# A change to a kernel

A Trainium2 kernel in Tile for eight cores. Each change is traced through the code before it is run; then its result is given, and at the end why.

## The inputs

From the reference program:

~~~python
kernel_name = 'mk_conv_preact_d2_conv_nchw384_ef7619'
~~~

The reference program's inputs, by name, type and shape, before any split over the cores:

~~~text
x: bfloat16 [8, 384, 32, 32]
L0_conv_ln_w: bfloat16 [384]
L0_conv_ln_b: bfloat16 [384]
L0_conv_in_proj_w: bfloat16 [1536, 384]
L0_conv_conv_w: bfloat16 [768, 3]
L0_conv_conv_b: bfloat16 [768]
L0_conv_x_proj_w: bfloat16 [56, 768]
L0_conv_dt_proj_w: bfloat16 [768, 24]
L0_conv_dt_proj_b: bfloat16 [768]
L0_conv_A_log: bfloat16 [768, 16]
L0_conv_D: bfloat16 [768]
L0_conv_out_proj_w: bfloat16 [384, 768]
L0_conv_mlp_w1: bfloat16 [1536, 384]
L0_conv_mlp_b1: bfloat16 [1536]
L0_conv_mlp_w2: bfloat16 [384, 1536]
L0_conv_mlp_b2: bfloat16 [384]
L1_conv_gate_w: bfloat16 [384, 4]
L1_conv_gate_b: bfloat16 [4]
L1_conv_w1: bfloat16 [4, 384, 384]
L1_conv_b1: bfloat16 [4, 384]
L1_conv_w2: bfloat16 [4, 384, 384]
L1_conv_b2: bfloat16 [4, 384]
~~~

## The kernel

This version passes the check below. Parts that the changes do not touch are left out, as marked.

~~~python
from contextlib import ExitStack
import ml_dtypes
import numpy as np
import concourse.bass as bass
from concourse import mybir
from concourse.libnrt import PhysicalAddress, get_dma_mask_from_physical, logical_to_physical_core_id
F32 = mybir.dt.float32
BF = mybir.dt.bfloat16
AF = mybir.ActivationFunctionType
ALU = mybir.AluOpType
AX = mybir.AxisListType
ET = mybir.EngineType
P = 128
CT = 3
DB = 6
NS = 16
HT = 12
L = 1024
TC = 512
NB = TC // P
SEGS = ((0, 0, 512), (1, 0, 256), (1, 256, 256))
def input_shard_spec():
    return {"x": (("core_a", "core_b", "hbm"), None, None, None)}
def kernel(tc, ins, outs):
    nc = tc.nc
    out = outs[0]
    with ExitStack() as es:
        es.enter_context(nc.allow_low_precision(reason="bf16 operands"))
        es.enter_context(nc.allow_non_contiguous_dma(reason="small parameter loads"))
        K = Kern(tc, ins, out, es)
        with tc.manual_schedule(engines={ET.PE, ET.Activation, ET.DVE, ET.Pool, ET.SP}):
            K.run()
class Kern:
    ZR = NB * NS * P
    def __init__(self, tc, ins, out, es):
        self.tc, self.nc, self.ins, self.out, self.es = tc, tc.nc, ins, out, es
        self.cp = es.enter_context(tc.tile_pool(name="cp", bufs=1))
        self.ps = es.enter_context(tc.tile_pool(name="ps", bufs=1, space=bass.MemoryType.PSUM))
        self.scanning, self.phase = False, None
        self.dram = es.enter_context(tc.tile_pool(name="dr", bufs=1, space=bass.MemoryType.DRAM))
    def c(self, shape, dt, name, tag=None, bufs=1):
        return self.cp.tile(shape, dt, name=name, tag=tag or name, bufs=bufs)
    def open_banks(self, scanning):
        if self.phase is not None:
            self.phase.close()
        self.phase = self.es.enter_context(ExitStack())
        self.scanning = scanning
        self.pb = self.phase.enter_context(
            self.tc.tile_pool(name="pb%d" % int(scanning) + ("a" if self.turn is None else "b"), bufs=1,
                              space=bass.MemoryType.PSUM)
        )
        self.turn = -1
    turn = None
    def g(self, dt=F32, tag="g"):
        n = 512 if dt == F32 else 1024
        if tag == "g":
            return self.ps.tile([P, n], dt, name="psg", tag="g", bufs=3)
        if tag == "y":
            return self.pb.tile([P, n], dt, name="psy", tag="y", bufs=1)
        if self.scanning:
            return self.pb.tile([P, 2 * n], dt, name="psb", tag="b", bufs=2)
        return self.pb.tile([P, n], dt, name="psb", tag="b", bufs=4)
    def nb(self):
        self.turn = (self.turn + 1) % 7
        return self.g(tag="gb"[self.turn % 2] if self.turn < 6 else "b")
    def act(self, out, in_, func, bias=0.0, scale=1.0):
        return self.nc.scalar.activation(out, in_, func, bias=bias, scale=scale)
    def warm(self, n):
        ps = self.nb()
        for _ in range(n):
            self.nc.tensor.matmul(
                ps[:].rearrange("p (a b) -> p a b", a=4), lhsT=self.ones[:],
                rhs=self.ones[:].unsqueeze(1).to_broadcast([P, 4, P]), start=True, stop=True,
            )
    def run(self):
        self.open_banks(False)
        self.load()
        self.params()
        sc, sh = self.groupnorm1()
        self.layernorm0(sc, sh)
        self.first_chunk(sc, sh)
        self.open_banks(True)
        self.scan_all()
        self.open_banks(False)
        self.tail()
    def load(self):
        nc, ins = self.nc, self.ins
        self.xt = self.c([P, CT, L], BF, "xt")
        xv = ins["x"][0].rearrange("(k p) h w -> p k (h w)", p=P)
        for k in range(CT):
            (nc.sync, nc.scalar, nc.sync)[k].dma_start(out=self.xt[:, k, :], in_=xv[:, k, :])
        nc.scalar.preload_act_table_set("natural_log_exp_and_others")
        grp = (np.arange(384)[:, None] // 12 == np.arange(384)[None, :] // 12)
        gt = nc.inline_tensor(np.ascontiguousarray(grp.astype(ml_dtypes.bfloat16)), name="grpmat")
        self.gmat = self.c([P, CT, 384], BF, "gmat")
        nc.scalar.dma_start(out=self.gmat[:], in_=gt[:, :].rearrange("(k p) c -> p k c", p=P))
        self.w_in = self.c([P, CT, HT * P], BF, "w_in", tag="w_in")
        wi = ins["L0_conv_in_proj_w"]
        nc.sync.dma_start_transpose(self.w_in[:, :, 0:DB * P], wi[0:DB * P, :])
        self.rows = self.c([64, P], BF, "rows")
        r = 0
        self.vec_at = {}
        for name, n in (
            ("L0_conv_ln_w", 3), ("L0_conv_ln_b", 3), ("L0_conv_conv_b", 6), ("L0_conv_dt_proj_b", 6),
            ("L0_conv_D", 6), ("L0_conv_mlp_b1", 12), ("L0_conv_mlp_b2", 3), ("L1_conv_b1", 12),
        ):
            src = ins[name]
            if len(src.shape) == 2:
                src = src.rearrange("e (k p) -> (e k) p", p=P)
            else:
                src = src.rearrange("(k p) -> k p", p=P)
            nc.sync.dma_start(out=self.rows[r:r + n, :], in_=src)
# ... lines 113 to 115 left out
        self.cw = self.c([P, DB, 3], BF, "cw")
        nc.gpsimd.dma_start(out=self.cw[:], in_=ins["L0_conv_conv_w"].rearrange("(j p) k -> p j k", p=P))
        self.nat_x = self.c([56, DB * P], BF, "nat_x", tag="hid", bufs=2)
        nc.gpsimd.dma_start(out=self.nat_x[:], in_=ins["L0_conv_x_proj_w"][:, :])
        self.nat_dt = self.c([P, DB, 24], BF, "nat_dt")
        nc.gpsimd.dma_start(out=self.nat_dt[:], in_=ins["L0_conv_dt_proj_w"].rearrange("(j p) r -> p j r", p=P))
        self.alog = self.c([P, DB, NS], BF, "alog")
        nc.gpsimd.dma_start(out=self.alog[:], in_=ins["L0_conv_A_log"].rearrange("(j p) n -> p j n", p=P))
        nc.sync.dma_start_transpose(self.w_in[:, :, DB * P:], wi[DB * P:, :])
    def late_loads(self):
        nc, ins = self.nc, self.ins
# ... lines 127 to 133 left out
        def small():
            nc.sync.dma_start(out=self.gw[:], in_=ins["L1_conv_gate_w"].rearrange("(k p) e -> p k e", p=P))
            nc.sync.dma_start(out=self.gb[:], in_=ins["L1_conv_gate_b"].rearrange("(a e) -> a e", a=1))
            nc.sync.dma_start(out=self.b2[:], in_=ins["L1_conv_b2"][:, :])
# ... lines 138 to 142 left out
    def zero_diag(self):
        nc = self.nc
        self.zd = self.dram.tile([P * (self.ZR + 1)], BF, name="zd")
        z = self.c([P, 2048], BF, "zeros", tag="hid", bufs=2)
        nc.gpsimd.memset(z[:], 0.0)
        full = self.zd[0:P * self.ZR].rearrange("(t b r) -> t b r", t=P, b=NB)
        nc.sync.dma_start(out=full, in_=z[:].unsqueeze(1).to_broadcast([P, NB, 2048]))
    def put_diag(self, half=0):
        diag = self.zd[:].rearrange("(t r) -> t r", r=self.ZR + 1)[:, 0:self.ZR]
        diag = diag.rearrange("t (m q) -> t m q", q=P)[:, half * 32:, 0]
        self.nc.sync.dma_start(out=diag, in_=self.bt[:, half:, :, :].rearrange("p h t n -> p (h t n)"))
    def get_diag(self, ch, half, parts=1):
        dg = self.c([P, NB, 8, P], BF, "dg", tag="dg", bufs=3)
        src = self.zd[0:P * self.ZR].rearrange("(t h b n q) -> t h b n q", t=P, h=2, b=NB, n=8)
        self.diag[ch, half] = dg
        m = NB // parts
        return [
            lambda i=i: self.nc.sync.dma_start(
                out=dg[:, i * m:(i + 1) * m, :, :], in_=src[:, half, i * m:(i + 1) * m, :, :]
            )
            for i in range(parts)
        ]
    def get_c(self, ch, half, parts=1):
        cb = self.c([P, 8, TC], BF, "cb", tag="cb", bufs=3)
        self.Cb[ch, half] = cb
        m = 8 // parts
        return [
            lambda i=i: self.nc.sync.dma_start(
                out=cb[:, i * m:(i + 1) * m, :],
                in_=self.cd[ch][half * 8 + i * m:half * 8 + (i + 1) * m, :].partition_broadcast(P),
            )
            for i in range(parts)
        ]
    def load_e1(self):
        self.w_e1 = self.c([P, CT, HT * P], BF, "w_e1", tag="w_in")
        self.nc.sync.dma_start_transpose(self.w_e1[:], self.ins["L1_conv_w1"].rearrange("e d c -> (e d) c"))
    def params(self):
        nc = self.nc
        self.ones = self.c([P, P], BF, "ones")
        nc.gpsimd.memset(self.ones[:], 1.0)
        self.ident = self.c([P, P], BF, "ident")
        nc.gpsimd.affine_select(
            self.ident[:], self.ones[:], pattern=[[1, P]], compare_op=ALU.is_equal, fill=0.0,
            base=0, channel_multiplier=-1,
        )
        self.inv_c = self.c([P, P], BF, "inv_c")
        nc.gpsimd.memset(self.inv_c[:], 1.0 / P)
        self.eps = self.c([P, 1], F32, "eps")
        nc.gpsimd.memset(self.eps[:], 1e-5)
        self.w_x = self.c([P, DB, 64], BF, "w_x")
        nc.gpsimd.memset(self.w_x[:], 0.0)
        self.xtail = self.c([P, DB, 2], BF, "xtail")
        nc.gpsimd.memset(self.xtail[:], 0.0)
        self.st2 = self.c([P, CT, 4, 6], F32, "st2")
        self.e0 = self.c([P, DB, 2, NS], F32, "e0")
# ... lines 198 to 201 left out
        for t in self.dA:
            nc.gpsimd.memset(t[:, :, 0:1], 0.0)
        self.zero_diag()
        self.warm(8)
        self.st1 = self.c([P, CT, 2, 6], F32, "st1")
        for k in range(CT):
            for h in range(2):
                nc.vector.bn_stats(self.st1[:, k, h, :], self.xt[:, k, h * 512:(h + 1) * 512])
    def params2(self):
        nc = self.nc
        pv = self.g(BF)
        nc.tensor.transpose(pv[:, 0:self.nrows], self.rows[0:self.nrows, :], self.ident[0:self.nrows, 0:self.nrows])
        self.vec = self.c([P, 64], F32, "vec")
        nc.vector.tensor_copy(self.vec[:, 0:self.nrows], pv[:, 0:self.nrows])
        def col(name):
            r = self.vec_at[name]
            return lambda k: self.vec[:, r + k:r + k + 1]
        self.v = {n: col(n) for n in self.vec_at}
    def params3(self):
# ... lines 221 to 232 left out
        self.A = self.c([P, DB, NS], F32, "A")
        self.act(self.A[:], self.alog[:], AF.Exp)
        nc.gpsimd.tensor_scalar(self.A[:], self.A[:], -1.0, None, op0=ALU.mult)
        self.dconv = self.c([P, DB, 3, P], BF, "dconv", tag="dconv")
        cwf = self.c([P, DB, 3], F32, "cwf")
        nc.gpsimd.tensor_copy(cwf[:], self.cw[:])
        nc.gpsimd.affine_select(
            self.dconv[:].rearrange("p j k q -> p (j k) q"),
            cwf[:].rearrange("p j k -> p (j k)").unsqueeze(2).to_broadcast([P, DB * 3, P]),
# ... lines 242 to 244 left out
        rD = self.vec_at["L0_conv_D"]
        nc.gpsimd.affine_select(
            self.dskip[:], self.vec[:, rD:rD + DB].unsqueeze(2).to_broadcast([P, DB, P]),
            pattern=[[0, DB], [1, P]], compare_op=ALU.is_equal, fill=0.0, base=0, channel_multiplier=-1,
        )
    def gn_affine(self, stats, nm):
# ... lines 251 to 261 left out
        for ko in range(CT):
            ks = [(k, i) for k in range(CT) if abs(k - ko) <= 1 for i in range(2)]
            for i, (k, part) in enumerate(ks):
                nc.tensor.matmul(
                    pg[:, ko * 2:ko * 2 + 2], lhsT=self.gmat[:, k, ko * P:(ko + 1) * P], rhs=mh[:, k, part, :],
                    start=(i == 0), stop=(i == len(ks) - 1),
                )
        gm = self.c([P, CT, 2], F32, nm + "gm")
        nc.vector.tensor_scalar(
            gm[:], pg[:, 0:CT * 2].rearrange("p (k s) -> p k s", s=2), 1.0 / 12.0, None, op0=ALU.mult
        )
        nc.vector.tensor_tensor(sq[:], gm[:, :, 0:1], gm[:, :, 0:1], op=ALU.mult)
# ... lines 274 to 276 left out
        sc = self.c([P, CT], F32, nm + "sc")
        self.act(sc[:], var[:], AF.Ln)
        self.act(sc[:], sc[:], AF.Exp, scale=-0.5)
        sh = self.c([P, CT], F32, nm + "sh")
        nc.vector.scalar_tensor_tensor(
# ... lines 282 to 284 left out
    def groupnorm1(self):
        r = self.gn_affine(self.st1, "g1")
        self.xn = self.c([P, CT, L], BF, "xn")
        return r
    def ln_norm(self, h, sc, sh):
        self.ln_scale(h, sc, sh)
        return self.ln_mean(h)
    def ln_scale(self, h, sc, sh):
        s = slice(h * 512, (h + 1) * 512)
        for k in range(CT):
            self.nc.vector.tensor_scalar(
                self.xn[:, k, s], self.xt[:, k, s], sc[:, k:k + 1], sh[:, k:k + 1], op0=ALU.mult, op1=ALU.add
            )
    def ln_mean(self, h):
        s = slice(h * 512, (h + 1) * 512)
        pm = self.g(tag="y")
        for k in range(CT):
            self.nc.tensor.matmul(pm[:], lhsT=self.inv_c[:], rhs=self.xn[:, k, s], start=(k == 0), stop=(k == 2))
        return pm
    def ln_center(self, h, k, pm, sq, pool):
# ... lines 305 to 308 left out
        )
        if pool is None:
            pass
        elif pool:
            self.nc.gpsimd.tensor_tensor(sq[k], d[:], d[:], op=ALU.mult)
        else:
            self.act(sq[k], d[:], AF.Square)
        return d
    def ln_var(self, sq, tag="y"):
        pe = self.g(tag=tag)
        for k in range(CT):
            self.nc.tensor.matmul(pe[:], lhsT=self.inv_c[:], rhs=sq[k], start=(k == 0), stop=(k == 2))
        return pe
    def ln_rstd(self, pe, v=None):
        if v is None:
            v = self.c([P, 512], F32, "lnv", tag="hid", bufs=2)[:]
        self.act(v, pe[:], AF.Ln, bias=self.eps[:], scale=1.0 / 3.0)
        rs = self.c([P, 512], BF, "lnr", tag="yg", bufs=6)
        self.act(rs[:], v, AF.Exp, scale=-0.5)
        return rs
    def ln_out(self, h, ds, rs, act=False):
        s = slice(h * 512, (h + 1) * 512)
        nc = self.nc
        for k in range(CT):
            nc.vector.tensor_tensor(ds[k][:], ds[k][:], rs[:], op=ALU.mult)
            w, b = self.v["L0_conv_ln_w"](k), self.v["L0_conv_ln_b"](k)
            if act:
                self.act(self.xn[:, k, s], ds[k][:], AF.Identity, bias=b, scale=w)
            else:
                nc.vector.tensor_scalar(self.xn[:, k, s], ds[k][:], w, b, op0=ALU.mult, op1=ALU.add)
    def layernorm0(self, sc, sh):
        sq = [self.h2[0][:, 0, :], self.h2[0][:, 1, :], self.h2[1][:, 0, :]]
        self.warm(8)
        pm = self.ln_norm(0, sc, sh)
        self.warm(6)
        ds = [self.ln_center(0, k, pm, sq, False) for k in range(CT)]
        pe = self.ln_var(sq)
        self.params2()
        self.params3()
        self.warm(9)
        rs = self.ln_rstd(pe, self.dA[4][:, 0, :])
        nc = self.nc
        nc.gpsimd.memset(self.dA[4][:, 0, 0:1], 0.0)
        self.ln_out(0, ds, rs)
    def first_chunk(self, sc, sh):
        nc = self.nc
        self.xc, self.dt, self.uT, self.diag, self.Cb, self.zs, self.cd, self.box, self.yg = ({} for _ in range(9))
        xms = []
        pss = [self.nb() for j in range(3)]
        for k in range(CT):
            for j in range(3):
# ... lines 360 to 363 left out
        for j in range(DB):
            if j < 3:
                ps = pss[j]
            else:
                ps = self.nb()
                self.mm3(ps, self.w_in, j * P, 0)
            xm = self.c([P, TC + 2], BF, "xm0", tag=("xm", "u")[j % 2], bufs=3)
            nc.gpsimd.tensor_copy(xm[:, 0:2], self.xtail[:, j, :])
            if j % 2:
                nc.vector.tensor_copy(xm[:, 2:TC + 2], ps[:])
            else:
                self.act(xm[:, 2:TC + 2], ps[:], AF.Copy)
            nc.gpsimd.tensor_copy(self.xtail[:, j, :], xm[:, TC:TC + 2])
            xms.append(xm)
        for j in range(DB):
            ps = self.nb()
            for k in range(3):
                nc.tensor.matmul(ps[:], lhsT=self.dconv[:, j, k, :], rhs=xms[j][:, k:k + TC], start=(k == 0), stop=(k == 2))
            xc = self.c([P, TC], BF, "xc", tag="xc", bufs=8)
            self.act(xc[:], ps[:], AF.Silu, bias=self.v["L0_conv_conv_b"](j))
            self.xc[0, j] = xc
        sq1 = self.c([P, CT, 512], BF, "xsq", tag="hid", bufs=2)
# ... lines 386 to 389 left out
        self.dbc_part(0, range(5, 6))
        ds1 = [self.ln_center(1, 0, pm1, sq1, None)]
        self.dbc_evac(0, nc.vector.tensor_copy)
        self.dt_part(0, 0)
        self.bt_part()
        self.dt_part(0, 1)
        self.bt_evac(nc.vector.tensor_copy, put=1)
        self.dt_evac(0, (0, 1))
        ds1 += [self.ln_center(1, k, pm1, sq1, None) for k in (1, 2)]
        cbs = self.get_c(0, 0, 2) + self.get_c(0, 1, 2)
        cbs[0]()
        dg = self.c([P, NB, 8, P], BF, "dg", tag="dg", bufs=3)
        self.diag[0, 0] = dg
        for i0 in (0, 4):
            for tb in range(NB):
                nc.gpsimd.affine_select(
                    dg[:, tb, i0:i0 + 4, :], self.bt[:, 0, tb, i0:i0 + 4].unsqueeze(2).to_broadcast([P, 4, P]),
                    pattern=[[0, 4], [1, P]], compare_op=ALU.is_equal, fill=0.0, base=0, channel_multiplier=-1,
                )
        self.u_unit(0, 0, nc.vector, pe=True)
        nc.scalar.preload_act_table_set("natural_log_exp_and_others")
        cbs[1]()
        self.get_diag(0, 1)[0]()
        self.late_c = cbs[2:]
        self.u_unit(0, 1, nc.vector)
        box = {}
        def squares():
            for k in range(CT):
                self.act(sq1[k], ds1[k][:], AF.Square)
        def var():
            box["pe"] = self.ln_var(sq1, "g")
        def rstd():
            box["rs"] = self.ln_rstd(box["pe"])
        self.ln1 = [squares, var, rstd, lambda: self.ln_out(1, ds1, box["rs"], act=True)]
    def dt_mm(self, ch, js):
        for j in js:
            self.dt_part(ch, j)
        self.dt_evac(ch, js)
    def dt_part(self, ch, j):
        ps = self.g()
        self.nc.tensor.matmul(ps[:], lhsT=self.w_dt[:, j * P:(j + 1) * P], rhs=self.dbc[0:24, :], start=True, stop=True)
        self.box["dt", j] = ps
    def dt_evac(self, ch, js):
        for j in js:
            dt = self.c([P, TC], BF, "dt", tag="dt", bufs=6)
            self.act(dt[:], self.box["dt", j][:], AF.Softplus, bias=self.v["L0_conv_dt_proj_b"](j))
            self.dt[ch, j] = dt
    def u_unit(self, ch, j, eng, pe=False):
        nc = self.nc
        u = self.c([P, TC + 2], BF, "u", tag="u", bufs=3)
        eng.tensor_tensor(u[:, 0:TC], self.dt[ch, j][:], self.xc[ch, j][:], op=ALU.mult)
        uT = self.c([P, NB, P], BF, "uT", tag="uT", bufs=6)
        if pe:
            pt = self.g(BF)
            for tb in range(NB):
                nc.tensor.transpose(pt[:, tb * P:(tb + 1) * P], u[:, tb * P:(tb + 1) * P], self.ident[:])
            nc.vector.tensor_copy(uT[:], pt[:, 0:NB * P].rearrange("p (t d) -> p t d", t=NB))
        else:
            nc.sync.dma_start_transpose(uT[:], u[:, 0:TC])
        self.uT[ch, j] = uT
    def dbc_unit(self, ch, evac):
        self.dbc_part(ch, range(DB))
        self.dbc_evac(ch, evac)
    def dbc_part(self, ch, js):
        if js[0] == 0:
            self.box["dbc"] = self.nb() if ch == 0 else self.g()
        for j in js:
            self.nc.tensor.matmul(
                self.box["dbc"][0:64, :], lhsT=self.w_x[:, j, :], rhs=self.xc[ch, j][:], start=(j == 0), stop=(j == DB - 1)
            )
    def dbc_evac(self, ch, evac):
        dbc = self.c([64, TC], BF, "dbc", tag="dbc", bufs=1)
        evac(dbc[:], self.box["dbc"][0:64, :])
        self.dbc = dbc
        cd = self.dram.tile([NS, TC], BF, name="cd%d" % ch)
        self.nc.sync.dma_start(out=cd[:, :], in_=dbc[48:64, :])
        self.cd[ch] = cd
    def bt_unit(self, ch, evac, put=0):
        self.bt_part()
        self.bt_evac(evac, put)
    def bt_part(self):
        pb = self.box["bt"] = self.g(BF)
        for tb in range(NB):
            self.nc.tensor.transpose(
                pb[:, tb * NS:(tb + 1) * NS], self.dbc[32:48, tb * P:(tb + 1) * P], self.ident[32:48, 32:48]
            )
    def bt_evac(self, evac, put=0):
        bt = self.c([P, 2, NB, 8], BF, "bt", tag="bt", bufs=1)
        evac(
            bt[:].rearrange("p h t n -> p t h n"),
            self.box["bt"][:, 0:NB * NS].rearrange("p (t h n) -> p t h n", t=NB, h=2),
        )
        self.bt = bt
        self.put_diag(put)
    def mm3(self, ps, w, col0, ch):
        for k in range(CT):
            self.nc.tensor.matmul(
                ps[:], lhsT=w[:, k, col0:col0 + P], rhs=self.xn[:, k, ch * TC:(ch + 1) * TC],
                start=(k == 0), stop=(k == CT - 1),
            )
    def z_part(self, ch, j):
        ps = self.box["z", j] = self.g()
        self.mm3(ps, self.w_in, (DB + j) * P, ch)
    def z_evac(self, ch, js):
        for j in js:
            zs = self.c([P, TC], BF, "zs", tag="zs", bufs=7)
            self.act(zs[:], self.box["z", j][:], AF.Silu)
            self.zs[ch, j] = zs
    def xm_part(self, ch, j):
        ps = self.box["xm", j] = self.g()
        self.mm3(ps, self.w_in, j * P, ch)
    def xm_evac(self, ch, js):
        for j in js:
            xm = self.c([P, TC + 2], BF, "xm", tag="xm", bufs=3)
            self.nc.gpsimd.tensor_copy(xm[:, 0:2], self.xtail[:, j, :])
            self.act(xm[:, 2:TC + 2], self.box["xm", j][:], AF.Copy)
            self.box["xms", j] = xm
    def conv_part(self, ch, j):
        ps = self.box["cv", j] = self.g()
        xm = self.box["xms", j]
        for k in range(3):
            self.nc.tensor.matmul(ps[:], lhsT=self.dconv[:, j, k, :], rhs=xm[:, k:k + TC], start=(k == 0), stop=(k == 2))
    def conv_evac(self, ch, js):
        for j in js:
            xc = self.c([P, TC], BF, "xc", tag="xc", bufs=8)
            self.act(xc[:], self.box["cv", j][:], AF.Silu, bias=self.v["L0_conv_conv_b"](j))
            self.xc[ch, j] = xc
    def plan(self):
        at, early = {}, {}
        nc = self.nc
        act_work = ("z_evac", "dt_evac", "xm_evac", "conv_evac", "dbc_evac", "bt_evac", "o_evac", "m1_evac",
                    "decay0_exp")
        def put(s, f, *a):
            if f.__name__ in act_work or f in (self.ln1[0], self.ln1[2], self.ln1[3]):
                early.setdefault(s // 2, []).append(lambda: f(*a))
            else:
                at.setdefault(s, []).append(lambda: f(*a))
        def group(s, part, evac, ch, js, lag=2, **kw):
            for i, j in enumerate(js):
                put(s + (i if lag else min(i, 1)), part, ch, j)
            put(s + len(js) - 1 + lag, evac, ch, js)
        A, B = (0, 1, 2), (3, 4, 5)
        copy = lambda o, i: self.act(o, i, AF.Copy)
        for s, u in zip((1, 4, 7, 10), self.ln1):
            put(s, u)
        put(1, self.late_c[0])
        put(3, self.late_c[1])
        for s, u in zip((12, 30, 40, 50, 66), self.late_loads()):
            put(s, u)
        group(12, self.z_part, self.z_evac, 0, A)
        for j in (2, 3, 4):
            put(17, self.dt_part, 0, j)
        put(20, self.dt_evac, 0, (2, 3, 4))
        put(20, self.dt_part, 0, 5)
        put(22, self.dt_evac, 0, (5,))
        for i, j in enumerate((2, 3, 4, 5)):
            put(22 + 3 * i, self.u_unit, 0, j, nc.gpsimd)
        group(30, self.xm_part, self.xm_evac, 1, A)
        group(35, self.z_part, self.z_evac, 0, B, 3)
        group(40, self.conv_part, self.conv_evac, 1, A, 0)
        group(46, self.xm_part, self.xm_evac, 1, B)
        group(51, self.z_part, self.z_evac, 1, A, 3)
        group(56, self.conv_part, self.conv_evac, 1, B, 0)
        put(62, self.dbc_part, 1, range(3)); put(63, self.dbc_part, 1, range(3, 6))
        put(65, self.dbc_evac, 1, copy)
        put(67, self.bt_part)
        put(68, self.bt_evac, copy)
        group(68, self.dt_part, self.dt_evac, 1, A)
        for i, j in enumerate(A):
            put(74 + 3 * i, self.u_unit, 1, j, nc.gpsimd)
            put(74 + 3 * i, self.decay0, j)
        def fetch(half, kind, i):
            if i == 0:
                self.box["f", kind] = (self.get_diag if kind == 0 else self.get_c)(1, half, 2)
            self.box["f", kind][i]()
        for s, half, kind, i in ((73, 0, 0, 0), (75, 0, 0, 1), (77, 0, 1, 0), (79, 0, 1, 1),
                                 (90, 1, 0, 0), (91, 1, 0, 1), (93, 1, 1, 0), (95, 1, 1, 1)):
            put(s, fetch, half, kind, i)
        put(82, self.decay0_exp, A)
        group(84, self.dt_part, self.dt_evac, 1, B)
        group(89, self.z_part, self.z_evac, 1, B, 3)
        for i, j in enumerate(B):
            put(90 + 3 * i, self.u_unit, 1, j, nc.gpsimd)
            put(90 + 3 * i, self.decay0, j)
        put(100, self.decay0_exp, B)
        for seg in (1, 2):
            for db in range(DB):
                put(96 + 48 * (seg - 1) + 8 * db - 7, self.inject, seg, db)
        put(99, self.load_e1)
        for k in range(CT):
            put(104 + 2 * k, self.o_part, 0, k, range(3))
            put(105 + 2 * k, self.o_part, 0, k, range(3, 6))
            put(107 + 2 * k, self.o_evac, 0, k)
        for i in range(2):
            group(112 + 12 * i, self.m1_part, self.m1_evac, 0, range(6 * i, 6 * i + 3))
            group(116 + 12 * i, self.m1_part, self.m1_evac, 0, range(6 * i + 3, 6 * i + 6), 0)
        for k in range(CT):
            for i in range(3):
                put(132 + 5 * k + i, self.m2_part, 0, k, range(4 * i, 4 * i + 4))
            put(136 + 5 * k, self.m2_fin, 0, k)
        for k in range(CT):
            put(152 + k, self.o_part, 1, k, range(6))
            put(154 + 2 * k, self.o_evac, 1, k)
        for h in range(6):
            put(161 + h // 2, self.m1_part, 1, h)
            put(164 + h // 3, self.m1_part, 1, h + 6)
        put(164, self.m1_evac, 1, range(6))
        put(166, self.m1_evac, 1, range(6, 12))
        for k in range(CT):
            for i in range(2):
                put(168 + 2 * k + i, self.m2_part, 1, k, range(6 * i, 6 * i + 6))
            put(171 + 2 * k, self.m2_fin, 1, k)
        for k in range(CT):
            put(177 + k, self.o_part, 2, k, range(3))
            put(185 + k, self.o_part, 2, k, range(3, 4))
        self.hold = {10, 20, 28, 58, 64, 82}
        return at, early
    def decay0(self, db):
        first = self.dt[1, db][:].rearrange("p (s t) -> p s t", s=2)[:, :, 0:1].to_broadcast([P, 2, NS])
        self.nc.gpsimd.tensor_tensor(
            self.e0[:, db, :, :], self.A[:, db, :].unsqueeze(1).to_broadcast([P, 2, NS]), first, op=ALU.mult
        )
    def decay0_exp(self, dbs):
        e = self.e0[:, dbs[0]:dbs[-1] + 1, :, :].rearrange("p d s n -> p (d s n)")
        self.act(e, e, AF.Exp)
    def inject(self, seg, db):
        v = self.c([P, NS], BF, "vinj", bufs=3)
        self.nc.gpsimd.tensor_tensor(v[:], self.e0[:, db, seg - 1, :], self.state[:, db, :], op=ALU.mult)
        self.vinj[seg, db] = v
    def scan_all(self):
        nc = self.nc
        groups = [(seg, db, n) for seg, (_, _, w) in enumerate(SEGS) for db in range(DB)
                  for n in range(0, NS, L // w)]
        LEAD, LAG = 4, 4
        yps, self.vinj = {}, {}
        pend = []
        at, early = self.plan()
        zeroed = {}
        def view(t, w):
            return t[:].rearrange("p a t -> p (a t)").rearrange("p (m t) -> p m t", t=w)
        def emit_exp(p):
            seg, db, n = groups[p]
            ch, off, w = SEGS[seg]
            dA = view(self.dA[p % 5], w)
            if zeroed.setdefault(p % 5, TC) != w:
                nc.vector.memset(dA[:, :, 0:1], 0.0)
                zeroed[p % 5] = w
            for i in range(L // w):
                self.act(
                    dA[:, i, 1:], self.dt[ch, db][:, off + 1:off + w], AF.Exp, scale=self.A[:, db, n + i:n + i + 1]
                )
        def side(s):
            for u in at.get(s, ()):
                u()
        def input_group(p):
            seg, db, n = groups[p]
            ch, off, w = SEGS[seg]
            pb = pbs[p] = self.g(tag="b")
# ... lines 648 to 653 left out
                        start=True, stop=(seg == 0 or tb > 0),
                    )
                if seg:
                    nc.tensor.matmul(
                        pb[:, i * w:i * w + 1], lhsT=self.ident[:], rhs=self.vinj[seg, db][:, n + i:n + i + 1],
                        start=False, stop=True,
                    )
        for p in range(LEAD):
            emit_exp(p)
        pbs, done = {}, LEAD
        input_group(0)
        for p, (seg, db, n) in enumerate(groups):
            ch, off, w = SEGS[seg]
            m = L // w
            for u in early.get(p, ()):
                u()
            while p not in self.hold and done < min(p + LEAD + 1, len(groups)):
                emit_exp(done)
                done += 1
            if p + 1 < len(groups):
                input_group(p + 1)
            pb = pbs.pop(p)
            h2 = self.h2[p % 4]
            nc.vector.tensor_tensor_scan(
                h2[:].rearrange("p a t -> p (a t)"), self.dA[p % 5][:].rearrange("p a t -> p (a t)"), pb[:],
                initial=0.0, op0=ALU.mult, op1=ALU.add,
            )
            hc = self.hc[p % 5]
            (nc.vector if p == len(groups) - 1 else nc.gpsimd).tensor_tensor(
                view(hc, w), view(h2, w), self.Cb[ch, n // 8][:, n % 8:n % 8 + m, off:off + w], op=ALU.mult
            )
            pend.append((seg, db, n, view(hc, w)))
            if seg < len(SEGS) - 1:
                nc.sync.dma_start(out=self.state[:, db, n:n + m], in_=view(h2, w)[:, :, w - 1])
            if p >= LAG:
                self.sum_group(pend.pop(0), yps)
            side(2 * p)
            side(2 * p + 1)
        for p in pend:
            self.sum_group(p, yps)
    def sum_group(self, item, yps):
        nc = self.nc
        seg, db, n, hc = item
        ch, off, w = SEGS[seg]
        m = L // w
        if n == 0:
            yp = yps[seg, db] = self.g(tag="y")
            nc.tensor.matmul(
                yp[:, 0:w], lhsT=self.dskip[:, db, :], rhs=self.xc[ch, db][:, off:off + w], start=True, stop=False
            )
        yp = yps[seg, db]
        for i in range(m):
            nc.tensor.matmul(yp[:, 0:w], lhsT=self.ident[:], rhs=hc[:, i, :], start=False, stop=(n + i == NS - 1))
        if n == NS - m:
            if off == 0:
                self.yg[ch, db] = self.c([P, TC], BF, "yg", tag="yg", bufs=6)
            nc.vector.tensor_tensor(
                self.yg[ch, db][:, off:off + w], yp[:, 0:w], self.zs[ch, db][:, off:off + w], op=ALU.mult
            )
    def o_part(self, seg, k, dbs):
        ch, off, w = SEGS[seg]
        if dbs[0] == 0:
            self.box["o", k] = self.g()
        for db in dbs:
            self.nc.tensor.matmul(
                self.box["o", k][:, 0:w], lhsT=self.w_out[:, db, k * P:(k + 1) * P],
                rhs=self.yg[ch, db][:, off:off + w], start=(db == 0), stop=(db == DB - 1),
            )
    def o_evac(self, seg, k, vector=False):
        w = SEGS[seg][2]
        if k == 0:
            self.t1 = self.c([P, CT, w], BF, "t1", tag="dconv")
        if vector:
            self.nc.vector.tensor_copy(self.t1[:, k, :], self.box["o", k][:, 0:w])
        else:
            self.act(self.t1[:, k, :], self.box["o", k][:, 0:w], AF.Copy)
    def m1_part(self, seg, h):
        w = SEGS[seg][2]
        per = TC // w
        if h % per == 0:
            self.box["bank"] = self.nb() if seg == 2 else self.g()
        ps = self.box["m1", h] = self.box["bank"][:, h % per * w:(h % per + 1) * w]
        for k in range(CT):
            self.nc.tensor.matmul(
                ps, lhsT=self.w_m1[:, k, h * P:(h + 1) * P], rhs=self.t1[:, k, :], start=(k == 0), stop=(k == CT - 1)
            )
    def m1_evac(self, seg, hs):
        w = SEGS[seg][2]
        for h in hs:
            if h % 6 == 0:
                self.box["hid", h // 6] = self.c([P, 6, w], BF, "hid", tag="hid", bufs=2)
            self.act(self.box["hid", h // 6][:, h % 6, :], self.box["m1", h], AF.Gelu, bias=self.v["L0_conv_mlp_b1"](h))
    def m2_part(self, seg, k, hs):
        w = SEGS[seg][2]
        if hs[0] == 0:
            self.box["m2", k] = self.nb() if seg == 2 else self.g()
        for h in hs:
            self.nc.tensor.matmul(
                self.box["m2", k][:, 0:w], lhsT=self.w_m2[:, h, k * P:(k + 1) * P],
                rhs=self.box["hid", h // 6][:, h % 6, :], start=(h == 0), stop=(h == HT - 1),
            )
    def m2_fin(self, seg, k):
        ch, off, w = SEGS[seg]
        t0 = ch * TC + off
        x2 = self.xt[:, k, t0:t0 + w]
        self.nc.vector.scalar_tensor_tensor(
            x2, self.box["m2", k][:, 0:w], self.v["L0_conv_mlp_b2"](k), x2, op0=ALU.add, op1=ALU.add
        )
        for i in range(0, w, 256):
            self.nc.vector.bn_stats(self.st2[:, k, (t0 + i) // 256, :], x2[:, i:i + 256])
    def mlp_last(self):
        for k in range(CT):
            self.o_part(2, k, range(DB - 2, DB))
        for k in range(CT):
            self.o_evac(2, k, k == 1)
        for h in range(HT):
            self.m1_part(2, h)
            self.m1_evac(2, (h,))
        self.nc.scalar.preload_act_table_set("natural_log_exp_and_others")
        self.m2_part(2, 0, range(9))
        self.m2_part(2, 1, range(9))
        for k in range(2):
            self.m2_part(2, k, range(9, HT))
            self.m2_fin(2, k)
        self.m2_part(2, 2, range(HT))
        self.m2_fin(2, 2)
    def tail(self):
        nc, tc = self.nc, self.tc
        self.mlp_last()
        self.warm(10)
        sc, sh = self.gn_affine(self.st2, "g2")
        self.warm(8)
        xn = self.xn
        for h in range(2):
            hs = slice(h * TC, (h + 1) * TC)
            for k in range(CT):
                if k == 2:
                    self.act(xn[:, k, hs], self.xt[:, k, hs], AF.Identity, bias=sh[:, k:k + 1], scale=sc[:, k:k + 1])
                else:
                    nc.vector.tensor_scalar(
                        xn[:, k, hs], self.xt[:, k, hs], sc[:, k:k + 1], sh[:, k:k + 1], op0=ALU.mult, op1=ALU.add
                    )
        NT = L // P
        pg = self.g(tag="y")
        for tb in range(NT):
            for k in range(CT):
                nc.tensor.matmul(
# ... lines 801 to 809 left out
        def layer1(h, es):
            for e in es:
                for d in range(CT):
                    ps = self.nb()
                    for k in range(CT):
                        nc.tensor.matmul(
                            ps[:], lhsT=self.w_e1[:, k, (e * CT + d) * P:(e * CT + d + 1) * P],
                            rhs=xn[:, k, h * TC:(h + 1) * TC], start=(k == 0), stop=(k == CT - 1),
                        )
                    self.act(hd(h, e, d), ps[:], AF.Relu, bias=self.v["L1_conv_b1"](e * CT + d))
        t3 = lambda nm: self.c([P, NT, 4], F32, nm)
        t2 = lambda nm: self.c([P, NT], F32, nm)
# ... lines 822 to 825 left out
        nc.vector.tensor_tensor(sco[:], pgv, bc(m), op=ALU.subtract)
        self.act(sco[:], sco[:], AF.Exp)
        layer1(0, range(1))
        sm = t2("gsum")
# ... lines 830 to 849 left out
        nc.vector.tensor_tensor(w1[:], v[1][:], v[0][:], op=ALU.subtract)
        self.act(w1[:], w1[:], AF.Exp)
        nc.vector.tensor_scalar(w1[:], w1[:], 1.0, None, op0=ALU.add)
        nc.vector.reciprocal(w1[:], w1[:])
        w1b = self.c([P, NT], BF, "w1b")
# ... lines 855 to 862 left out
        for h in range(2):
            pw = self.nb()
            for i in range(4):
                nc.tensor.matmul(
# ... lines 867 to 870 left out
        mine = self.c([1, 8], F32, "mine")
        nc.vector.tensor_scalar(mine[:], pa[0:1, 0:8], 1.0, None, op0=ALU.min)
        allf = self.c([1, 8, 8], F32, "allf")
        with tc.collective(replica_groups=[list(range(8))], shared_outs=[allf[:]], sems=1) as cc:
# ... lines 875 to 894 left out
        for h in range(2):
            pc = self.nb()
            for i in range(4):
                nc.tensor.matmul(
                    pc[0:4, i * P:(i + 1) * P], lhsT=cT[:, h * 4 + i, :], rhs=self.ident[:], start=True, stop=True
                )
            self.act(ce[:, h * 512:(h + 1) * 512], pc[0:4, :], AF.Copy)
        cbc = []
        for e in range(4):
# ... lines 904 to 906 left out
        def scale(h, es):
            for e in es:
                for d in range(CT):
                    nc.vector.tensor_tensor(hd(h, e, d), hd(h, e, d), cbc[e][:, h * TC:(h + 1) * TC], op=ALU.mult)
# ... lines 911 to 917 left out
        for h, k in pieces:
            s = slice(h * TC, (h + 1) * TC)
            ps = self.nb()
            nc.tensor.matmul(ps[:], lhsT=self.b2[:, k * P:(k + 1) * P], rhs=ce[:, s], start=True, stop=False)
            for e in range(4):
                for d in range(CT):
                    nc.tensor.matmul(
                        ps[:], lhsT=self.w_e2[:, d, (e * CT + k) * P:(e * CT + k + 1) * P], rhs=hd(h, e, d),
                        start=False, stop=(e == 3 and d == CT - 1),
                    )
            nc.vector.tensor_tensor(res[:, k, s], ps[:], self.xt[:, k, s], op=ALU.add)
# ... lines 929 to 931 left out
        with tc.collective(replica_groups=[list(range(8))], shared_outs=[e[:] for e in every], sems=6) as cc:
            for arm in tc.SwitchCoreId([ET.Pool, ET.SP]):
# ... lines 934 to 936 left out
                if rank:
                    root = PhysicalAddress.from_phys(phys[0], node_id=arm.node_id_4)
                    for i, (h, k) in enumerate(pieces):
                        cc.remote_dma(
                            every[i][:, rank, :], res[:, k, h * TC:(h + 1) * TC], remote_sem=cc.sems[i],
                            pid=root.pnc, routing_id=root.rid,
                            dma_engine_mask=get_dma_mask_from_physical(arm.pa.phys, phys[0]),
                        )
                else:
                    cc.wait_entry_barrier(synchronizes=[e[:] for e in every])
                    inc = sum(get_dma_mask_from_physical(q, phys[0]).bit_count() for q in phys[1:])
                    for i, (h, k) in enumerate(pieces):
                        s = slice(h * TC, (h + 1) * TC)
                        nc.sync.dma_start(out=outp(k)[:, 0, s], in_=res[:, k, s])
# ... lines 951 to 953 left out
~~~

## The check

Each version is built for the chip and then run in the instruction-level simulator with its race detector on. The run must end, and the outputs must be finite and agree with the reference within bounds. A version can fail by a data race, a semaphore race, a deadlock, NaN or inf, wrong values, a read of memory that it has not written, or a refusal by the build. The simulator fills memory that was never written with NaN and refuses most reads of bytes that still belong to an earlier tile. Tile gives a tile its slot at its first write; tiles of one tag take their slots in the order in which the code first writes them, while other ready work may be reordered; a deadlock over slots is found when the kernel is built.

## Change 1, to the kernel above

~~~diff
--- before.py
+++ after.py
@@ -65,8 +65,8 @@
         return self.g(tag="gb"[self.turn % 2] if self.turn < 6 else "b")
     def act(self, out, in_, func, bias=0.0, scale=1.0):
         return self.nc.scalar.activation(out, in_, func, bias=bias, scale=scale)
-    def warm(self, n):
-        ps = self.nb()
+    def warm(self, n, ps=None):
+        ps = self.nb() if ps is None else ps
         for _ in range(n):
             self.nc.tensor.matmul(
                 ps[:].rearrange("p (a b) -> p a b", a=4), lhsT=self.ones[:],
@@ -431,7 +431,7 @@
         self.box["dt", j] = ps
     def dt_evac(self, ch, js):
         for j in js:
-            dt = self.c([P, TC], BF, "dt", tag="dt", bufs=6)
+            dt = self.c([P, TC], BF, "dt", tag="dt", bufs=7)
             self.act(dt[:], self.box["dt", j][:], AF.Softplus, bias=self.v["L0_conv_dt_proj_b"](j))
             self.dt[ch, j] = dt
     def u_unit(self, ch, j, eng, pe=False):
@@ -492,8 +492,11 @@
         self.mm3(ps, self.w_in, (DB + j) * P, ch)
     def z_evac(self, ch, js):
         for j in js:
-            zs = self.c([P, TC], BF, "zs", tag="zs", bufs=7)
-            self.act(zs[:], self.box["z", j][:], AF.Silu)
+            if ch and j > 2:
+                zs = self.c([P, TC + 2], BF, "xm", tag="xm", bufs=3)
+            else:
+                zs = self.c([P, TC], BF, "zs", tag="zs", bufs=6)
+            self.act(zs[:, 0:TC], self.box["z", j][:], AF.Silu)
             self.zs[ch, j] = zs
     def xm_part(self, ch, j):
         ps = self.box["xm", j] = self.g()
@@ -552,12 +555,10 @@
         group(56, self.conv_part, self.conv_evac, 1, B, 0)
         put(62, self.dbc_part, 1, range(3)); put(63, self.dbc_part, 1, range(3, 6))
         put(65, self.dbc_evac, 1, copy)
-        put(67, self.bt_part)
+        put(66, self.bt_part)
         put(68, self.bt_evac, copy)
-        group(68, self.dt_part, self.dt_evac, 1, A)
-        for i, j in enumerate(A):
-            put(74 + 3 * i, self.u_unit, 1, j, nc.gpsimd)
-            put(74 + 3 * i, self.decay0, j)
+        group(67, self.dt_part, self.dt_evac, 1, A, 3)
+        group(72, self.dt_part, self.dt_evac, 1, B, 0)
         def fetch(half, kind, i):
             if i == 0:
                 self.box["f", kind] = (self.get_diag if kind == 0 else self.get_c)(1, half, 2)
@@ -565,44 +566,48 @@
         for s, half, kind, i in ((73, 0, 0, 0), (75, 0, 0, 1), (77, 0, 1, 0), (79, 0, 1, 1),
                                  (90, 1, 0, 0), (91, 1, 0, 1), (93, 1, 1, 0), (95, 1, 1, 1)):
             put(s, fetch, half, kind, i)
-        put(82, self.decay0_exp, A)
-        group(84, self.dt_part, self.dt_evac, 1, B)
-        group(89, self.z_part, self.z_evac, 1, B, 3)
+        for j, s in enumerate((74, 76, 79, 82, 85, 94)):
+            put(s, self.u_unit, 1, j, nc.gpsimd)
+            put(74 + j, self.decay0, j)
         for i, j in enumerate(B):
-            put(90 + 3 * i, self.u_unit, 1, j, nc.gpsimd)
-            put(90 + 3 * i, self.decay0, j)
-        put(100, self.decay0_exp, B)
+            put(78 + 2 * i, self.z_part, 1, j)
+        put(84, self.z_evac, 1, B)
+        put(88, self.decay0_exp, range(DB))
         for seg in (1, 2):
             for db in range(DB):
                 put(96 + 48 * (seg - 1) + 8 * db - 7, self.inject, seg, db)
         put(99, self.load_e1)
-        for k in range(CT):
-            put(104 + 2 * k, self.o_part, 0, k, range(3))
-            put(105 + 2 * k, self.o_part, 0, k, range(3, 6))
-            put(107 + 2 * k, self.o_evac, 0, k)
+        def spread(s, f, seg, *work):
+            for i, (k, js) in enumerate(work):
+                put(s + 2 * i, f, seg, k, js)
+        spread(96, self.o_part, 0, *((k, range(5)) for k in range(CT)))
+        for k in range(CT):
+            put(104, self.o_part, 0, k, range(5, 6))
+            put(107 + 3 * k, self.o_evac, 0, k)
         for i in range(2):
-            group(112 + 12 * i, self.m1_part, self.m1_evac, 0, range(6 * i, 6 * i + 3))
-            group(116 + 12 * i, self.m1_part, self.m1_evac, 0, range(6 * i + 3, 6 * i + 6), 0)
-        for k in range(CT):
-            for i in range(3):
-                put(132 + 5 * k + i, self.m2_part, 0, k, range(4 * i, 4 * i + 4))
-            put(136 + 5 * k, self.m2_fin, 0, k)
-        for k in range(CT):
-            put(152 + k, self.o_part, 1, k, range(6))
-            put(154 + 2 * k, self.o_evac, 1, k)
+            for h in range(3):
+                put(117 + 12 * i + 2 * h, self.m1_part, 0, 6 * i + h)
+            put(122 + 12 * i, self.m1_evac, 0, range(6 * i, 6 * i + 3))
+            group(122 + 12 * i, self.m1_part, self.m1_evac, 0, range(6 * i + 3, 6 * i + 6), 0)
+        for k in range(CT):
+            spread(138 + 6 * k, self.m2_part, 0, *((k, range(4 * i, 4 * i + 4)) for i in range(3)))
+            put(145 + 6 * k, self.m2_fin, 0, k)
+        for k in range(CT):
+            put(156 + 2 * k, self.o_part, 1, k, range(6))
+            put(158 + 2 * k, self.o_evac, 1, k)
         for h in range(6):
-            put(161 + h // 2, self.m1_part, 1, h)
-            put(164 + h // 3, self.m1_part, 1, h + 6)
-        put(164, self.m1_evac, 1, range(6))
-        put(166, self.m1_evac, 1, range(6, 12))
-        for k in range(CT):
-            for i in range(2):
-                put(168 + 2 * k + i, self.m2_part, 1, k, range(6 * i, 6 * i + 6))
-            put(171 + 2 * k, self.m2_fin, 1, k)
-        for k in range(CT):
-            put(177 + k, self.o_part, 2, k, range(3))
-            put(185 + k, self.o_part, 2, k, range(3, 4))
-        self.hold = {10, 20, 28, 58, 64, 82}
+            put(163 + h // 2 * 2, self.m1_part, 1, h)
+            put(170 + h // 3, self.m1_part, 1, h + 6)
+        put(170, self.m1_evac, 1, range(6))
+        put(172, self.m1_evac, 1, range(6, 12))
+        for k in range(CT):
+            spread(175 + 4 * k, self.m2_part, 1, (k, range(6)), (k, range(6, 12)))
+            put(179 + 4 * k, self.m2_fin, 1, k)
+        for k in range(CT):
+            put(185 + 2 * k, self.o_part, 2, k, range(3))
+            put(190, self.o_part, 2, k, range(3, 4))
+            put(191, self.o_part, 2, k, range(4, 5))
+        self.hold = {10, 20, 28, 36, 61, 67, 85}
         return at, early
     def decay0(self, db):
         first = self.dt[1, db][:].rearrange("p (s t) -> p s t", s=2)[:, :, 0:1].to_broadcast([P, 2, NS])
@@ -685,10 +690,11 @@
             pend.append((seg, db, n, view(hc, w)))
             if seg < len(SEGS) - 1:
                 nc.sync.dma_start(out=self.state[:, db, n:n + m], in_=view(h2, w)[:, :, w - 1])
-            if p >= LAG:
+            while len(pend) > (LAG if p < len(groups) - 3 else 2):
                 self.sum_group(pend.pop(0), yps)
             side(2 * p)
             side(2 * p + 1)
+        self.warm(6, self.g(tag="b")[:, 0:TC])
         for p in pend:
             self.sum_group(p, yps)
     def sum_group(self, item, yps):
@@ -729,7 +735,7 @@
             self.act(self.t1[:, k, :], self.box["o", k][:, 0:w], AF.Copy)
     def m1_part(self, seg, h):
         w = SEGS[seg][2]
-        per = TC // w
+        per = TC // w if seg < 2 else 1
         if h % per == 0:
             self.box["bank"] = self.nb() if seg == 2 else self.g()
         ps = self.box["m1", h] = self.box["bank"][:, h % per * w:(h % per + 1) * w]
@@ -763,7 +769,7 @@
             self.nc.vector.bn_stats(self.st2[:, k, (t0 + i) // 256, :], x2[:, i:i + 256])
     def mlp_last(self):
         for k in range(CT):
-            self.o_part(2, k, range(DB - 2, DB))
+            self.o_part(2, k, range(DB - 1, DB))
         for k in range(CT):
             self.o_evac(2, k, k == 1)
         for h in range(HT):
~~~

### Trace

1. Hunks in order.
- `warm`: optional `ps`, else `nb()`.
- `dt`: tag `dt` goes from 6 to 7 slots.
- `z_evac`: tag `zs` goes from 7 to 6 slots; chunk 1 with j>2 goes to tag `xm` (3 slots, `TC + 2` columns), through `zs[:, 0:TC]`.
- `plan`: `bt_part` at 66; `dt_part`/`dt_evac` of chunk 1 moved; `u_unit`, `decay0`, `decay0_exp`, `z_part` moved; output and MLP parts re-spaced through `spread`; new `hold`.
- `scan_all`: drain of `pend` with lag 2 in the last three groups; a `warm(6, ...)` on a `b` tile after the loop.
- `m1_part`: `per` is 1 for segment 2.
- `mlp_last`: `o_part` covers only db 5.

2. Method. `manual_schedule` covers all five engines, so code order is taken as engine order. A slot wait can close a cycle only if a tile's first write stands before the last access of the tile it displaces. In iteration p the order is: `early[p]` (evacuations with s//2 == p), exps, `input_group(p+1)`, scan, `sum_group`, then `side(2p)` and `side(2p+1)`. There are 48+24+24 = 96 groups, so s ends at 191. Lines of `scan_all`, `input_group` and `late_loads` are partly left out.

3. Do 7 `dt` slots suffice for the early `dt_evac` of B? `group(67, ..., A, 3)` evacuates at 72 (p=36), and `group(72, ..., B, 0)` at 74 (p=37). Twelve tiles are written in all: at p=37 the three B tiles need dt(0,2), dt(0,3) and dt(0,4) free, leaving dt(0,5) and six of chunk 1 live, which is 7. dt(0,4) is last read by `emit_exp` of group 39. With `done < min(p + LEAD + 1, ...)`, after p=35 `done` is 40; p=36 is in `hold`, so nothing of db 5 matters yet. Group 39 was emitted at p=35 at the latest. `u_unit(0, 4)` stood at s=28. The fit is exact, and it closes.

4. Do the new holds starve a scan or overwrite `dA`? At a held p, `done` is p+4, so group p has its decays. At p=37 exps 40 and 41 are emitted into dA[0] and dA[1], last used by groups 35 and 36, both scanned by then. The holds 61, 67 and 85 are isolated, with the same arithmetic.

5. Does `zs` with 6 slots block? Chunk 1 A is written at 51+2+3 = 56, p=28. It displaces zs(0,0..2). zs(0,2) is read by the `sum_group` of group 23, which runs at p=27. That is one iteration earlier, so there is no cycle.

6. The `xm` slots: chunk 1 B of xm is last read by `conv_part` at 57 (p=28). The zs tiles of j=3..5 are written at 84 (p=42), after `z_part` at 78, 80, 82. `sum_group` reads `[:, off:off + w]`, at most column 512, which the write to `0:TC` covers. No later xm tile exists to displace them. w_in's last read is at 82, before `load_e1` at 99.

7. The three `g` banks, first stretch: dbc 62, bt 66, dt 67, 68, 69. The tile at 68 displaces dbc, evacuated at p=32; the one at 69 displaces bt, evacuated early in p=34, the same iteration but ahead of `side`. The dt tiles at 72, 73, 73 follow the A evacuation early in p=36. The z tiles at 78..82 follow p=37. All displaced readers come first.

8. The `g` banks, segment 0 output: `spread(96, ...)` opens three tiles at 96, 98, 100 with db 0..4, and db 5 follows at 104. yg(0,4) is written when group 39 is summed, p=43; yg(0,5) with group 47 at p=51, while s=104 is p=52. Evacuations 107, 110, 113 fall in p=53, 55, 56, before m1 at 117 (p=58). Each accumulation has a whole bank of 512 fp32, so the `has_written` clearing that the Trainium skill (PSUM page) describes per bank does not cross groups.

9. MLP segment 0: m1 at 117, 119, 121, evacuated early p=61; 122, 123, 123 follow, evacuated p=62. Second half: 129, 131, 133, evacuated p=67; 134, 135, 135, evacuated p=68. m2 tiles open at 138, 144, 150, with fins at 145, 151, 157, each after its third part (142, 148, 154). `t1` is complete at p=56 and last read at 135.

10. Segment 1: `o_part` at 156, 158, 160 displaces m2 tiles finished at 145, 151, 157. yg(1,5) first half comes with group 71 at p=75, before p=78. Evacuations are p=79, 80, 81. m1 banks open at 163, 165, 167, where 163 is in p=81 after the k=2 evacuation. Banks at 170, 170, 171 follow the evacuation early in p=85; h=8 opens a bank at 170 and h=9 uses it at 171. They leave at p=86. m2 opens at 175, 179, 183; fins are 179, 183, 187.
Segment 2 `o_part` opens at 185, 187, 189, displacing tiles finished at 179, 183 and 187. Every one is later.

11. Drain: at p=92 `pend` holds 89..92 after the pop. At p=93 it pops 89, 90, 91; at 94, 92; at 95, 93. Groups 94 and 95 go to the final loop. Is yg(1,4) ready for `put(191, ..., range(4, 5))`? Group 91 ends db 4 and is summed at p=93, while 191 is in p=95. db 3 (group 87) is summed at p=91, before 190. The `y` bank for db 5 opens at p=94 after DVE's read of db 4.
`mlp_last` then adds db 5, with `stop` at DB-1: every db is counted once.

12. `uT` has 6 slots: uT(1,4) at 85 (p=42) needs group 39's input, emitted at p=38; uT(1,5) at 94 (p=47) needs group 47's, emitted at p=46. uT(1,0) at 74 is there before `input_group(48)` at p=47. The added transposes remain on `nc.sync`, one stream.

13. `decay0(j)` at 74+j reads dt(1,j), written at p=36/37. `decay0_exp` at 88 runs early in p=44, with `range(DB)` giving the slice 0:6; the last `decay0` is at 79. The first `inject` is at 89, after it. yg's 6 slots: yg(1,0) at p=55 displaces yg(0,0), last read at s=100 (p=50).

14. The new warm: `self.g(tag="b")` is [P,1024] fp32 in the open scanning pool; columns 0:512 are one bank and split as 4×128. It displaces group 94's tile, whose scan is in p=94. Nothing reads it. Indexing the slice with `[:]` is an AP of an AP, as in `x2[:, i:i + 256]`. Operands are bf16 `ones`, legal for TensorE.

15. `per = 1` in segment 2: each h takes `nb()` and slice 0:256, evacuated by the next call. After twelve calls, m2 tiles for k=0, 1 take `b`, `b`, and k=2 takes `g`; those tags have 4 and 3 slots, and no earlier holder is still unread. The three o tiles in `g` are evacuated first.
SBUF: dt +1024 bytes, zs −1024 bytes per partition, net zero.

16. Weighing: no fault was found. The riskiest access is dt(1,5)'s write at p=37 into the seventh slot freed by dt(0,4); `done` reaching 40 at p=35 closes it. Residual risk lies in the partly omitted `late_loads` and `input_group`. The forecast is a pass.

Verdict before the run: it passes the check (chance of passing: 90 in 100).

### Result

The version passed the check.

## Why change 1 passed

A near version deadlocked:

~~~text
concourse.bass_interp.DeadlockException: Deadlock detected!
Tile yg_1797 (needed by I-1798, InstTensorTensor from kernel.py::716) is waiting for a slot of tag 'yg' (without tag= or offset=, a tile's tag is its name) of pool 'cp' (bufs=6); all of that tag's slots are held by yg_1109, yg_1291, yg_1491, yg_1681, yg_736, yg_918.
Tile psy_1822 (needed by I-1823, InstMatmult from kernel.py::707) is waiting for a slot of tag 'y' of pool 'pb1b' (bufs=1); all of that tag's slots are held by psy_1703.
If the tiles on a line above must be live at the same time, raise bufs= for their tag or give some of them another tag.
[cut]
~~~

From that version to this one:

~~~diff
--- before.py
+++ after.py
@@ -581,8 +581,8 @@
             for i, (k, js) in enumerate(work):
                 put(s + 2 * i, f, seg, k, js)
-        spread(104, self.o_part, 0, (0, range(4)), (0, range(4, 6)), (1, range(4)), (1, range(4, 6)),
-               (2, range(4)), (2, range(4, 6)))
-        for k in range(CT):
-            put(108 + 4 * k, self.o_evac, 0, k)
+        spread(96, self.o_part, 0, *((k, range(5)) for k in range(CT)))
+        for k in range(CT):
+            put(104, self.o_part, 0, k, range(5, 6))
+            put(107 + 3 * k, self.o_evac, 0, k)
         for i in range(2):
             for h in range(3):
~~~

Tag `yg` has 6 slots, so the first segment-1 tile, yg(1,0), reuses the slot of yg(0,0). It is written when group 51 is summed, in iteration 55. `spread(96, self.o_part, 0, ...)` gives the last reader of yg(0,0), `o_part(0, 2, range(5))`, s=100, iteration 50. Only db 5 is left for s=104 (iteration 52), and yg(0,5) is displaced only in iteration 75.

The near version put `(2, range(4))` at 104+8=112, iteration 56, after that iteration's `sum_group`. The message's six held `yg` tiles fit chunk 0, and `yg_1797` fits yg(1,0). Its write on DVE waits for yg(0,0)'s release by that matmul. On PE, group 52's skip matmul comes earlier in iteration 56 and needs the single `y` bank: `psy_1822` waits on `psy_1703`, which that same DVE multiply must read. So PE never reaches `o_part`. The message does not print (ch, db), but only `sum_group` names tiles `yg`, in the order chunk 0 and then chunk 1. With six of them held, `yg_1797` is yg(1,0), where the printed lines close the cycle.

The rule comes from the code (engine order under `manual_schedule`) and the message: a displaced tile's last access must precede, in engine order, the new tile's first write if that is on the same engine, and whatever waits on that write or on work behind it. The kernel before the change had `range(3)` for k=2 at s=108, iteration 54, so it was safe. The near version deadlocked at build, so nothing reached a chip.

The trace in hindsight. Right cause: the deciding line is in step 13, "yg(1,0) at p=55 displaces yg(0,0), last read at s=100 (p=50)", recounted and true. Its counts hold; only the word "added" in step 12 is wrong, since the six chunk 1 transposes were there before and are only moved. Step 16 ranked the dt(1,5) slot as riskiest; that write is safe as step 3 counts it, but the place that broke in the near version was the `yg` slot, closed only in passing and without the `y` bank that makes the cycle. Step 12 rests partly on the left-out lines of `input_group`, while the `emit_exp` that step 3 counts is printed in full; the pass settles the doubt over step 12's slots, since a deadlock over slots is found when the kernel is built.

To carry over. When reads of slotted tiles are moved in a side-work schedule, find the iteration in which the next tile of that tag is first written, and check that every read of the displaced tile is issued before that write where the same engine does both, and in any case before the next instruction that waits on that write, such as the next user of a single-slot PSUM tag.
